# A change to a kernel

A Trainium2 kernel in Tile. Each change is traced through the code before it is run; then its result is given, and at the end why.

## The inputs

The reference program's inputs, by name, type and shape:

~~~text
x: float32 [6250, 128]
src: int32 [206250]
dst: int32 [206250]
edge_attr_128: float32 [206250, 128]
edge_attr_4: float32 [206250, 4]
edge_attr_8: float32 [206250, 8]
L0_gnn_W_l: float32 [128, 128]
L0_gnn_b_l: float32 [128]
L0_gnn_W_r: float32 [128, 128]
L0_gnn_b_r: float32 [128]
L0_gnn_W_e: float32 [128, 128]
L0_gnn_att: float32 [8, 16]
L0_gnn_b_att: float32 [128]
L0_gnn_W1: float32 [128, 512]
L0_gnn_b1: float32 [512]
L0_gnn_W2: float32 [512, 128]
L0_gnn_b2: float32 [128]
L0_gnn_g1: float32 [128]
L0_gnn_be1: float32 [128]
L0_gnn_g2: float32 [128]
L0_gnn_be2: float32 [128]
L1_gnn_W1_0e: float32 [32, 64]
L1_gnn_W1_1o: float32 [32, 64]
L1_gnn_W_mlp1: float32 [8, 64]
L1_gnn_W_mlp2: float32 [64, 64]
L1_gnn_Wp_00: float32 [64, 32]
L1_gnn_Wp_01: float32 [64, 32]
L1_gnn_Wp_10: float32 [64, 32]
L1_gnn_Wp_11: float32 [64, 32]
L1_gnn_W2_0e: float32 [64, 32]
L1_gnn_W2_1o: float32 [64, 32]
~~~

## The kernel

This version passes the check below. Parts that the changes do not touch are left out, as marked.

~~~python
import math
from contextlib import ExitStack
import concourse.bass as bass
import concourse.tile as tile
from concourse import mybir
from concourse._compat import with_exitstack
F32 = mybir.dt.float32
BF16 = mybir.dt.bfloat16
I32 = mybir.dt.int32
AF = mybir.ActivationFunctionType
OP = mybir.AluOpType
PSUM = bass.MemoryType.PSUM
DRAM = bass.MemoryType.DRAM
P = 128
D = 128
CH = 512
SUB = CH // P
LO = 64
# ... lines 19 to 26 left out
TU = 6
UE = TU * P
W = 32
H = 8
O = D // H
OW = O + 1
ZW = H * OW
G = 2
# ... lines 35 to 40 left out
def fast_sizes(n_nodes, n_edges):
    nt = -(-n_edges // P)
    nu = -(-nt // TU)
    up = -(-nu // P) * P
    return nu, up, -(-(n_nodes + 1) // P) * P
def fast_plan(n, e):
    nu, _, np_ = fast_sizes(n, e)
    nb = np_ // P
    cuts = [0, *range((nb - 1) % G or G, nb, G), nb]
    groups = [(b, c - b) for b, c in zip(cuts, cuts[1:])]
    done, need = [], [0] * nu
    for b, g in groups:
        q = min((b + g) * P / n, 1.0)
        u = min(nu - 1, int((q * e + SPREAD * math.sqrt(e * q * (1 - q))) / UE + 0.5))
        done.append(u)
# ... lines 56 to 58 left out
    left = nu - sum(head + tail)
    rest = (left % U,) if left % U else ()
    batches, u, end = [], 0, -2
    for m in head + rest + (U,) * (left // U) + tail:
        u += m
        end = max(u - 1, end + 2)
        batches.append((u - m, m, end))
    return groups, done, need, batches
END = object()
class Queue:
# ... lines 69 to 72 left out
    def step(self, u):
        n = len(self.groups)
        while self.next < min(n, self.first + self.lanes) and self.turns[self.next] <= u:
# ... lines 76 to 79 left out
        while self.first in self.ended:
            self.first += 1
    def rest(self):
        while self.first < len(self.groups):
            self.step(math.inf)
class Fast:
    def __init__(self, ctx, tc, n_nodes, n_edges, a, out):
# ... lines 87 to 90 left out
        self.NX = self.NP + W
        self.NT = self.NU * TU
# ... lines 93 to 99 left out
    def floats(self, pool, dx):
        df = pool.tile([P, UE + 2], F32, name="df")
        self.nc.scalar.activation(df, dx, AF.Copy)
        return df
    def prologue(self):
# ... lines 105 to 108 left out
        self.attb = keep.tile([P, TU // 2 * H, O], F32, name="fattb")
# ... lines 110 to 113 left out
        with tc.tile_pool(name="pro", bufs=1) as pro, tc.tile_pool(name="prow", bufs=3) as prow, \
                tc.tile_pool(name="prop", bufs=1, space=PSUM) as prop, tc.manual_schedule():
# ... lines 116 to 130 left out
            for j, df in enumerate([self.floats(prow, dx) for dx in dxs]):
# ... lines 132 to 137 left out
            nc.vector.tensor_scalar(bad[:, 2], bad[:, 2], float(W), None, op0=OP.is_ge)
# ... lines 139 to 147 left out
            for k in range(TU // 2):
                nc.vector.tensor_scalar(self.attb[:, k * H:(k + 1) * H], att.rearrange("p (h o) -> p h o", o=O),
                                        0.8, None, op0=OP.mult)
            nc.vector.tensor_scalar(att, att, 0.2, None, op0=OP.mult)
            for t, v in ((self.w3, pr), (self.b2, pb)):
                m = t.shape[1]
                hv = v.rearrange("p m (h o) -> p m h o", o=O)
                for i in range(m):
                    nc.vector.tensor_copy(t[:, i].rearrange("p (h o) -> p h o", o=OW)[:, :, :O], hv[:, i])
                nc.vector.tensor_mul(v, v, att[:, None, :].to_broadcast([P, m, D]))
                for i in range(m):
                    nc.vector.tensor_reduce(
                        t[:, i].rearrange("p (h o) -> p h o", o=OW)[:, :, O], hv[:, i],
                        axis=mybir.AxisListType.X, op=OP.add)
    def tables(self, acc, xlp):
        tc, nc, a, NU, UP, NP, NB, NX, NT = (
            self.tc, self.nc, self.a, self.NU, self.UP, self.NP, self.NB, self.NX, self.NT)
        J = UP // P
        keep, dram = self.fast, self.dram
        self.XL = dram.tile([NP, ZW], F32, name="fXL")
        self.XR = dram.tile([NX, 3, ZW], BF16, name="fXR")
        self.LB = dram.tile([UP, UE], BF16, name="fLB")
        self.NBG = dram.tile([UP, UE + 1], BF16, name="fNBG")
        self.HBG = dram.tile([UP, UE], BF16, name="fHBG")
        self.FEAT = dram.tile([NP, D], F32, name="fFEAT")
        self.BASE = dram.tile([NP, D], F32, name="fBASE")
        self.eps = keep.tile([P, 1], F32, name="feps")
        self.zero = keep.tile([P, 1, 1], F32, name="fzero")
        self.l = keep.tile([P, NU, TU], F32, name="fl")
        cst = keep.tile([P, a["consts"].shape[1]], F32, name="fcst")
        o = 0
        def c(w, rows=P):
            nonlocal o
# ... lines 181 to 187 stand in the diff
        with tc.tile_pool(name="tb1", bufs=1) as t1, tc.tile_pool(name="tb2", bufs=2) as t2, \
                tc.tile_pool(name="tbp", bufs=4, space=PSUM) as tp, \
                tc.tile_pool(name="trp", bufs=2, space=PSUM) as rp:
            xgs = []
            for u in range(min(RAW, NU)):
                xg = t1.tile([P, TU, D], F32, name="xg", bufs=RAW)
                for t in range(TU):
                    self.gather(xg[:, t, :], a["x"], u, t)
                xgs.append(xg)
            xts = []
            for i in range(0, NB, C):
                g = min(C, NB - i)
                xt = t1.tile([P, C * P], F32, name="xt", bufs=-(-NB // C))
                (nc.scalar if i else nc.sync).dma_start(xt[:, :g * P], a["xt"][:, i * P:(i + g) * P])
                xts += [xt[:, k * P:(k + 1) * P] for k in range(g)]
            nc.sync.dma_start(cst, a["consts"])
            rb = t1.tile([P, NU], I32, name="rb")
            nc.sync.dma_start(rb, raw(a["r0"], 0, [[0, P], [1, NU]]))
            nc.vector.memset(self.eps, 1e-5)
            nc.vector.memset(self.zero, 0.0)
            one = t1.tile([1, P], F32, name="one")
            nc.vector.memset(one, 1.0)
            def project(rows, which, bias=False):
                y = tp.tile([P, B, ZW], F32, name="y")
                g = len(rows)
                if bias:
                    nc.tensor.matmul(y[:, :g], one, self.b2[:1, which:which + 1].to_broadcast([1, g, ZW]),
                                     start=True, stop=False)
                for k, r in enumerate(rows):
                    nc.tensor.matmul(y[:, k], r, self.w3[:, which], start=not bias, stop=not bias or k == g - 1)
                return y[:, :g]
            def biased(to, y):
                nc.vector.tensor_add(to, y, self.b2[:, :1].to_broadcast([P, y.shape[1], ZW]))
# ... lines 221 to 237 left out
            nc.scalar.activation(acc, self.zero.to_broadcast([P, 2, NX]), AF.Copy)
# ... lines 239 to 248 left out
            for u, xg in enumerate(xgs):
                xgt = t1.tile([P, UE + 1], F32, name="cf")
                for t0 in range(0, TU, 3):
                    ps = rp.tile([P, 3 * P], F32, name="x")
                    for t in range(t0, t0 + 3):
                        nc.tensor.transpose(ps[:, (t - t0) * P:(t - t0 + 1) * P], xg[:, t], self.ident)
                    nc.scalar.activation(xgt[:, t0 * P:(t0 + 3) * P], ps, AF.Copy)
                xls[u] = xlp.tile([P, TU, ZW], F32, name="xl")
                for t in range(0, TU, B):
                    biased(xls[u][:, t:t + B], project([xgt[:, k * P:(k + 1) * P] for k in range(t, t + B)], 0))
            def parts(i):
# ... lines 260 to 263 left out
                nc.scalar.activation(pt[:, :, 0], y, AF.Copy)
                yield
                nc.vector.tensor_sub(tb, y, pt[:, :, 0])
                nc.scalar.activation(pt[:, :, 1], tb, AF.Copy)
# ... lines 268 to 271 left out
            def places(u):
                m = min(P, NU - u)
                dt = t1.tile([P, UE + 2], I32, name="dt")[:, :m * TU]
                nc.scalar.dma_start(dt, a["dstt"][:, u * TU:(u + m) * TU])
                for _ in range(WAIT):
                    yield
                nc.vector.tensor_tensor(self.l[:, u:u + m], dt.rearrange("p (u t) -> p u t", t=TU),
                                        rf[:, u:u + m, None].to_broadcast([P, m, TU]), op=OP.subtract)
            rf = t1.tile([P, NU], F32, name="rf")
            nc.vector.tensor_copy(rf, rb)
            zb = t1.tile([W, 3, ZW], BF16, name="zb")
            nc.vector.memset(zb, 0.0)
            nc.sync.dma_start(self.XR[NP:], zb)
            def orders():
                for j in range(1, J):
                    dx = self.edges(t1, j, nc.scalar)
                    for _ in range(WAIT):
                        yield
                    yield from order(j, dx)
            def all_places():
                for u in range(0, NU, P):
                    yield from places(u)
            rest = [orders(), all_places()]
            pieces = [parts(i) for i in range(0, NB, B)]
            n = len(pieces) + 2
            for k in range(n):
                for i in (k, k - 1, k - 2):
                    if 0 <= i < len(pieces):
                        next(pieces[i])
                for r in rest:
                    next(r, None)
            for r in rest:
                for _ in r:
                    pass
        return xls
    def gather(self, to, table, u, t):
        g = u * TU + t
        self.nc.gpsimd.indirect_dma_start(
# ... lines 310 to 316 stand in the diff
        return oh
    def attention(self, acc, xlp, xls):
        tc, nc, a, NU = self.tc, self.nc, self.a, self.NU
        with ExitStack() as st:
            def pool(n, b, **k):
                return st.enter_context(tc.tile_pool(name=n, bufs=b, **k))
            ld, wk, b1, b2 = pool("ld", 3), pool("wk", 2), pool("b1", 1), pool("b2", 2)
            zp, mp, xp = pool("zp", 3, space=PSUM), pool("mp", 2, space=PSUM), pool("xp", 1, space=PSUM)
            last = b1.tile([H, 1], F32, name="last0")
            nc.vector.memset(last, -BIG)
            of = {u: (b, u - v) for b, (v, m, _) in enumerate(self.batches) for u in range(v, v + m)}
            ohs, eas, zs, prs, lgs, ms, sbs, nds = {}, {}, {}, {}, {}, {}, {}, {}
            ws = {"last": (H, last)}
            def load(u):
                if u >= RAW:
                    xls[u] = xlp.tile([P, TU, ZW], F32, name="xl")
                    for t in range(TU):
                        self.gather(xls[u][:, t, :], self.XL, u, t)
                ea = ld.tile([P, UE], F32, name="ea")
                nc.sync.dma_start(ea, a["eat"][u])
                lb = ld.tile([3 * W, UE], BF16, name="lb")
                nc.sync.dma_start(lb, raw(self.LB, u * UE, [[0, 3 * W], [1, UE]]))
                r = nc.sync.value_load(self.r0[0:1, u:u + 1], min_val=0, max_val=self.n)
                xr = ld.tile([3 * W, ZW], BF16, name="xr")
                for i in range(3):
                    nc.sync.dma_start(xr[i * W:(i + 1) * W], self.XR[bass.ds(r, W), i, :])
                eas[u] = ea, lb, xr
            def places(u):
                oht = ohs[u] = wk.tile([3 * W, UE], BF16, name="oht")
                nc.vector.tensor_scalar(oht, eas[u][1], self.i96[:3 * W], None, op0=OP.is_equal)
            def terms(u, half):
                ea, _, xr = eas[u]
                xl, oht = xls[u], ohs[u]
# ... lines 350 to 355 left out
                if half == 0:
                    nc.tensor.matmul(z, self.ident, xl[:, :3, :].rearrange("p t f -> p (t f)"),
# ... lines 358 to 360 left out
            def linear(u):
                prs[u] = wk.tile([P, TU * H, OW], F32, name="pr")
                for k in range(2):
# ... lines 364 to 366 left out
                    nc.scalar.activation(prs[u][:, 3 * H * k:3 * H * (k + 1), O],
                                         z.rearrange("p (h o) -> p h o", o=OW)[:, :, O], AF.Copy)
            def parts(u):
                for k in range(2):
                    z = zs.pop((u, k)).rearrange("p (h o) -> p h o", o=OW)
                    nc.vector.scalar_tensor_tensor(prs[u][:, 3 * H * k:3 * H * (k + 1), :O], z[:, :, :O], 0.0,
                                                   self.attb, op0=OP.max, op1=OP.mult)
            def logits(u):
                b, i = of[u]
                if i == 0:
                    lgs[b] = b2.tile([P, TU, R8], F32, name="lg")
                nc.vector.tensor_reduce(lgs[b][:, :, i * H:(i + 1) * H],
                                        prs.pop(u).rearrange("p (t h) o -> p t h o", h=H),
                                        axis=mybir.AxisListType.X, op=OP.add)
            def rows(b):
                v, m, _ = self.batches[b]
                R = m * H
                nb = b1.tile([R8, UE + 1], BF16, name="nb")
                nc.sync.dma_start(nb[:R], raw(self.NBG, v * (UE + 1), [[UE + 1, m], [0, H], [1, UE + 1]]))
                hb = b1.tile([R8, UE], BF16, name="hb")
                nc.sync.dma_start(hb[:R], raw(self.HBG, v * UE, [[UE, m], [0, H], [1, UE]]))
                lgt = b1.tile([R8, UE], F32, name="lgt")
                for t0 in range(0, TU, 4):
                    n = min(4, TU - t0)
                    ps = mp.tile([R8, 512], F32, name="m")
                    for k in range(n):
                        nc.tensor.transpose(ps[:R, k * P:(k + 1) * P], lgs[b][:, t0 + k, :R], self.ident)
                    nc.scalar.activation(lgt[:R, t0 * P:(t0 + n) * P], ps[:R, :n * P], AF.Copy)
                ws[b] = R, nb, hb, lgt
            def peaks(b):
                R, nb, hb, lgt = ws[b]
                up = b2.tile([R8, UE], F32, name="up")
                h = UE // 2
                nc.vector.tensor_tensor_scan(up[:R, :h], nb[:R, :h], lgt[:R, :h], -BIG, op0=OP.add, op1=OP.max)
                nc.vector.tensor_tensor_scan(up[:R, h:], nb[:R, h:UE], lgt[:R, h:], up[:R, h - 1:h],
                                             op0=OP.add, op1=OP.max)
                pk = b1.tile([R8, UE], F32, name="pk")
                nc.vector.tensor_tensor_scan(pk[:R, h:][:, ::-1], nb[:R, h + 1:][:, ::-1], up[:R, h:][:, ::-1], -BIG,
                                             op0=OP.add, op1=OP.max)
                nc.vector.tensor_tensor_scan(pk[:R, :h][:, ::-1], nb[:R, 1:h + 1][:, ::-1], up[:R, :h][:, ::-1],
                                             pk[:R, h:h + 1], op0=OP.add, op1=OP.max)
                c_ps = mp.tile([R8, 1], F32, name="m")
                L, last = ws["last"]
                nc.tensor.matmul(c_ps[:R], self.ident[:L, L - H:L - H + R], last, start=True, stop=False)
                nc.tensor.matmul(c_ps[:R], self.sh1[:R, :R], up[:R, UE - 1:], start=False, stop=True)
                cr = b1.tile([R8, 1], F32, name="cr")
                nc.scalar.activation(cr[:R], c_ps[:R], AF.Copy)
                ws["last"] = R, up[:R, UE - 1:]
                ws[b] = R, hb, pk, cr
            def shifts(b):
                R, hb, pk, cr = ws[b]
                gd = b1.tile([R8, UE], F32, name="gd")
                for s in (slice(0, UE // 2), slice(UE // 2, UE)):
                    nc.vector.scalar_tensor_tensor(gd[:R, s], hb[:R, s], cr[:R], pk[:R, s], op0=OP.add, op1=OP.max)
                sc = b2.tile([R8, 1], F32, name="sc")
                nc.vector.tensor_scalar(sc[:R], cr[:R], gd[:R, 0:1], 0.0, op0=OP.subtract, op1=OP.min)
                nc.scalar.activation(sc[:R], sc[:R], AF.Exp)
                sd = b2.tile([R8, U], F32, name="sd")
                nc.scalar.activation(sd[:R], self.bmask[:R], AF.Copy, scale=sc[:R])
                ws[b] = R, gd, sd
            def weights(b):
                R, gd, sd = ws[b]
                lg = lgs.pop(b)
                ex = xp.tile([P, TU, R], F32, name="ex")
                nc.tensor.matmul(ex, self.ident, lg[:, :, :R], start=True, stop=False)
                for t in range(TU):
                    nc.tensor.matmul(ex[:, t, :], gd[:R, t * P:(t + 1) * P], self.negi[:R, :R],
                                     start=False, stop=(t == TU - 1))
                nc.scalar.activation(ex, ex, AF.Exp)
                for i in range(R // H):
                    xv = xls[self.batches[b][0] + i].rearrange("p t (h o) -> p t h o", o=OW)
                    nc.scalar.activation(xv[:, :, :, O], ex[:, :, i * H:(i + 1) * H], AF.Copy)
                s_ps = mp.tile([P, U], F32, name="m")
                nc.tensor.matmul(s_ps, self.e128[:R], sd[:R], start=True, stop=True)
                s = b2.tile([P, U], F32, name="s", bufs=3)
                nc.scalar.activation(s, s_ps, AF.Copy)
                ws[b] = ex, s
            def messages(u):
                b, i = of[u]
                xl = xls.pop(u)
                xv = xl.rearrange("p t (h o) -> p t h o", o=OW)[:, :, :, :O]
                for t in range(0, TU, 3):
                    v = xv[:, t:t + 3]
# ... lines 450 to 474 stand in the diff
                nc.vector.scalar_tensor_tensor(v, v, ws[b][1][:, i:i + 1], nds.pop(u), op0=OP.mult, op1=OP.add)
            when, due, begun, k = {}, {}, {}, -1
            for b, (v, m, end) in enumerate(self.batches):
                late = b < len(self.batches) - len(TAIL)
                begun[end + late] = b
                w = end + late + 2
                due[max(k, w), k < w] = b
                k = max(k + 1, w + late)
                for u in range(v, v + m):
                    busy = late and {k - 1, k - 2} & set(begun)
                    if len(when.get(k, ())) == (2 if k > NU - ENDING and not busy else 1):
                        k += 1
                    when.setdefault(k, []).append(u)
            AHEAD = 2
            for u in range(min(AHEAD, NU)):
                load(u)
# ... lines 491 to 498 stand in the diff
                    load(k + AHEAD)
                if k == 2:
# ... lines 501 to 508 stand in the diff
                    shifts(begun[k - 2])
                if (k, True) in due:
# ... lines 511 to 518 stand in the diff
                if k + AHEAD < NU:
                    places(k + AHEAD)
                if k < NU:
                    logits(k)
                for u, c in zip(got, cs):
                    collect(u, c)
                for u in now:
                    ohs[u] = self.one_hot(wk, u)
                    messages(u)
                if (k, False) in due:
                    weights(due[k, False])
                if k in begun:
                    rows(begun[k])
                if k > 1:
                    nodes.step(max(got, default=-1))
            nodes.rest()
    def moments(self, pool, v, g):
        nc = self.nc
        st = pool.tile([P, G, 6], F32, name="st")
        mv = pool.tile([P, G, 2], F32, name="mv")
        rs = pool.tile([P, G], F32, name="rs")
        for k in range(g):
            nc.vector.bn_stats(st[:, k, :], v[:, k, :])
        for k in range(g):
            nc.vector.bn_aggr(mv[:, k, :], st[:, k, :])
        nc.scalar.activation(rs[:, :g], mv[:, :g, 1], AF.Sqrt, bias=self.eps)
        return mv, rs
    def norm(self, v, g, mv, rs):
        nc = self.nc
        nc.vector.reciprocal(rs[:, :g], rs[:, :g])
# ... lines 549 to 551 left out
    def nodes(self, st, acc):
        tc, nc, a = self.tc, self.nc, self.a
        ident = self.ident
        nw, n1 = st.enter_context(tc.tile_pool(name="nw", bufs=1)), st.enter_context(tc.tile_pool(name="n1", bufs=2))
# ... lines 556 to 568 left out
        xl = nw.tile([P, lg, D], F32, name="xlast")
        nc.scalar.dma_start(xl, a["x"][lb * P:(lb + lg) * P].rearrange("(b p) f -> p b f", p=P))
        def group(b, g, lane):
# ... lines 572 to 574 left out
            def each(v):
                return v[:, None, :].to_broadcast([P, g, D])
            def columns(v):
                t_ps = psum(G * P)
                for k in range(g):
                    nc.tensor.transpose(t_ps[:, k * P:(k + 1) * P], v[:, k, :], ident)
                t = n1.tile([P, G * P], F32, name="vt")
                nc.scalar.activation(t[:, :g * P], t_ps[:, :g * P], AF.Copy)
                return t
            last = b == lb
            if last:
                xs = xl
            else:
                xs = n1.tile([P, G, D], F32, name="xs")
                nc.sync.dma_start(xs[:, :g], a["x"][blocks].rearrange("(b p) f -> p b f", p=P))
            n_ps = psum(G, D + H)
            for k in range(g):
                s = slice((b + k) * P, (b + k + 1) * P)
                nc.tensor.matmul(n_ps[:, k, D:], acc[:, 1, s], self.sel, start=True, stop=True)
                nc.tensor.transpose(n_ps[:, k, :D], acc[:, 0, s], ident)
            yield
            iv = n1.tile([P, G, H], F32, name="iv")
            nc.vector.tensor_scalar(iv[:, :g], n_ps[:, :g, D:], 1e-16, None, op0=OP.add)
            nc.vector.reciprocal(iv[:, :g], iv[:, :g])
            h = n1.tile([P, G, D], F32, name="h")
            nc.vector.tensor_mul(
                h[:, :g].rearrange("p g (h o) -> p g h o", o=O),
                n_ps[:, :g, :D].rearrange("p g (h o) -> p g h o", o=O),
                iv[:, :g, :, None].to_broadcast([P, g, H, O]))
# ... lines 604 to 617 left out
            gt = n1.tile([P, FF // P, G * P], F32, name="gt")
            for j in range(0, FF // P, 2):
                f_ps = psum(2, G * P)
# ... lines 621 to 628 left out
            y_ps = psum(G, D)
# ... lines 630 to 651 left out
            ft = n1.tile([P, G, D], F32, name="ft")
            s_ps = psum(G, 2 * D)
            for k in range(g):
                nc.tensor.matmul(s_ps[:, k, :], xt[:, k * P:(k + 1) * P], wfs, start=True, stop=True)
            nc.scalar.activation(ft[:, :g], s_ps[:, :g, :D], AF.Copy, scale=1.0 / math.sqrt(32.0))
# ... lines 657 to 663 left out
        return [group(b, g, f"n{i % 2}") for i, (b, g) in enumerate(self.groups)]
    def convolution(self):
        tc, nc, a, NU = self.tc, self.nc, self.a, self.NU
        NPR, CT, FB = -(-NU // 2), 2, 8
        PARTS = TU // CT
        with ExitStack() as st:
            def pool(n, b, **k):
                return st.enter_context(tc.tile_pool(name=n, bufs=b, **k))
            cw, ld, wk = pool("fcw", 1), pool("fcl", 3), pool("fck", 2)
# ... lines 673 to 675 left out
            at, xs, a4s = own_ps[:, :W], own_ps[:, 128:384], own_ps[:, 384:384 + 8 * TU]
            nc.vector.tensor_copy(at, self.iota)
# ... lines 678 to 688 left out
            fs, e8s, e4s, hs, h1s, ws, ms, os, ys, nds = ({} for _ in range(10))
            NQ = PARTS * NPR
            def units(p):
                return min(2, NU - 2 * p)
            def rows(p, c):
                return slice(2 * CT * c, 2 * CT * (c + 1), 3 - units(p)), slice(0, 2 * CT, 3 - units(p))
            def load(p):
# ... lines 696 to 701 left out
                e4s[p] = ld.tile([P, 2 * TU, 4], F32, name="e4", bufs=4)
                nc.sync.dma_start(e4s[p], a["e4t"][:, p * 2 * TU:(p + 1) * 2 * TU, :])
            def fetch(p):
                f = fs[p] = ld.tile([P, 2 * TU, D], F32, name="f", bufs=FB)
                for t in range(TU):
                    for i in range(units(p)):
                        self.gather(f[:, 2 * t + i, :], self.FEAT, 2 * p + i, t)
            def radial(p, k, half):
                (x, m), sc = (e8s[p], 1.0 / math.sqrt(8.0)) if k == 0 else ((h1s[p], m2), 1.0 / 8.0)
                if half == 0:
                    (h1s, hs)[k][p] = wk.tile([P, UE], F32, name=f"h{k}")
# ... lines 713 to 721 left out
            def scale(p, c):
                v = ms[p, c] = wk.tile([P, 2 * CT, 2 * D], F32, name="v", bufs=3)
                for t in range(CT):
                    for i in range(units(p)):
                        e = 2 * (c * CT + t) + i
                        nc.scalar.activation(v[:, 2 * t + i, :D], fs[p][:, e, :], AF.Copy,
                                             scale=e4s[p][:, e, 3:4])
            def products(p, c):
                all_, own = rows(p, c)
                m = units(p)
                n = m * CT
                f, w, v = fs[p][:, all_], ws.pop((p, c))[:, own], ms[p, c][:, own]
                oh = os[p, c] = wk.tile([P, CT, 2, W], F32, name="oh")
                nc.vector.tensor_tensor(
                    oh[:, :, :m],
                    self.l[:, 2 * p:2 * p + m, c * CT:(c + 1) * CT].rearrange("p u t -> p t u")[:, :, :, None]
                    .to_broadcast([P, CT, m, W]),
                    at[:, None, None, :].to_broadcast([P, CT, m, W]), op=OP.is_equal)
# ... lines 740 to 742 left out
                def three(x):
                    return x[:, :, None, :].to_broadcast([P, n, 3, 32])
# ... lines 745 to 749 left out
                y = wk.tile([P, 2 * CT, 3, 32], F32, name="y")[:, own]
                nc.vector.tensor_mul(y, vector, a4[:, all_, :3, None].to_broadcast([P, n, 3, 32]))
                r = wk.tile([P, 2 * CT, 32], F32, name="r")[:, own]
# ... lines 753 to 755 left out
                nc.vector.tensor_mul(parts(v[:, :, D:D + 96]), three(x),
                                     e4s[p][:, all_, :3, None].to_broadcast([P, n, 3, 32]))
                nc.vector.tensor_mul(v[:, :, D + 96:], w[:, :, 96:], r)
            def sums(p, c):
                v, oh = ms.pop((p, c)), os.pop((p, c))
                if c == 0:
                    ys[p] = yp.tile([P, 512], F32, name="y_ps")
                for t in range(CT):
                    for i in range(units(p)):
                        q = 2 * i + t
                        nc.tensor.matmul(ys[p][q * W:(q + 1) * W, :2 * D], oh[:, t, i], v[:, 2 * t + i],
                                         start=(c == 0), stop=(c == PARTS - 1))
            def settle(p):
                R = units(p) * 2 * W
                y = wk.tile([P, 2 * D], F32, name="yc")
                nc.scalar.activation(y[:R], ys.pop(p)[:R, :2 * D], AF.Copy)
                ys[p] = y[:R]
            def sum_up(p):
                y, m = ys.pop(p), units(p)
                nd = nds[p] = np_.tile([P, G, D], F32, name="ps")
                for j in range(2):
                    nc.tensor.matmul(nd[:, j, :m * W], y[:, j * D:(j + 1) * D], self.s2[:m * 2 * W, :m * W],
                                     start=True, stop=True)
            def collect(p):
                nd = nds.pop(p)
                for i in range(units(p)):
                    u = 2 * p + i
                    r = nc.vector.value_load(self.r0[0:1, u:u + 1], min_val=0, max_val=self.n)
                    v = acc[:, :, bass.ds(r, W)]
                    nc.vector.tensor_add(v, v, nd[:, :, i * W:(i + 1) * W])
# ... lines 786 to 795 left out
            for q in range(NQ + PARTS):
# ... lines 797 to 801 left out
                if c == 1 and p:
                    sum_up(p - 1)
# ... lines 804 to 806 left out
                if 0 < q <= NQ:
                    sums((q - 1) // PARTS, (q - 1) % PARTS)
# ... lines 809 to 821 left out
    def finish(self, st, yp, acc):
# ... lines 823 to 827 left out
        def group(b, g):
            blocks = slice(b * P, (b + g) * P)
            v = f2.tile([P, G, D], F32, name="v")
            nc.sync.dma_start(v[:, :g], self.BASE[blocks].rearrange("(b p) f -> p b f", p=P))
            yield
            ps = yp.tile([P, G, D], F32, name="ps")
# ... lines 834 to 849 left out
    def run(self):
        tc, nc = self.tc, self.nc
        with tc.tile_pool(name="frun", bufs=1) as self.fast, tc.manual_schedule():
            with tc.tile_pool(name="xla", bufs=1) as xla, tc.tile_pool(name="xlp", bufs=19) as xlp:
# ... lines 854 to 863 left out
):
    nc = tc.nc
    EP = src.shape[0] * src.shape[1]
    T = EP // P
    NCK = EP // CH
    NP = x.shape[0]
    NB = NP // P
    NH = NP // LO
    G = max(g for g in range(1, 14) if T % g == 0)
    NG = T // G
    const = ctx.enter_context(tc.tile_pool(name="const", bufs=1))
# ... lines 875 to 882 left out
    END = dram.tile([NH, LO], I32, name="END")
    HAS = dram.tile([NH, LO], F32, name="HAS")
# ... lines 885 to 888 left out
    nc.gpsimd.iota(jp, pattern=[[1, P]], base=0, channel_multiplier=-1)
    ident = const.tile([P, P], F32, name="ident")
    nc.vector.tensor_scalar(ident, jp, 0.0, None, op0=OP.is_equal)
# ... lines 892 to 895 left out
    with tc.tile_pool(name="tab", bufs=1) as tab, tc.tile_pool(name="tabw", bufs=3) as tabw, \
            tc.tile_pool(name="tabp", bufs=2, space=PSUM) as tabp:
# ... lines 898 to 902 left out
        for b, g in group_sizes(2):
            xt_ps = tabp.tile([P, 2, P], F32, name="xt_ps")
            for k in range(g):
                nc.tensor.transpose(xt_ps[:, k, :], x_sb[:, b + k, :], ident)
            xt = tabw.tile([P, 2, P], F32, name="xt")
            nc.scalar.activation(xt[:, :g], xt_ps[:, :g], AF.Copy)
# ... lines 909 to 911 left out
            for s in range(2):
                nc.vector.tensor_add(
                    xlr[:, s, b:b + g, :], y_ps[:, :g, s * D:(s + 1) * D],
                    blr[:, None, s * D:(s + 1) * D].to_broadcast([P, g, D]))
        nc.sync.dma_start(XL.rearrange("(p b) f -> p b f", b=NB), xlr[:, 0])
        nc.sync.dma_start(XR.rearrange("(p b) f -> p b f", b=NB), xlr[:, 1])
    with tc.tile_pool(name="srt", bufs=1) as srt, tc.tile_pool(name="srtw", bufs=2) as srtw:
        jf = srt.tile([P, P], F32, name="jf")
        nc.gpsimd.iota(jf, pattern=[[1, P]], base=0, channel_multiplier=0,
                       allow_small_or_imprecise_dtypes=True)
        identb = srt.tile([P, P], BF16, name="identb")
        nc.vector.tensor_copy(identb, ident)
        before = srt.tile([P, P], F32, name="before")
        nc.vector.tensor_scalar(before, jp, 0.0, None, op0=OP.is_lt)
        after = srt.tile([P, P], F32, name="after")
        nc.vector.tensor_scalar(after, jp, 0.0, None, op0=OP.is_gt)
        rec = srt.tile([P, T, 4], I32, name="rec")
        dst_i = srt.tile([P, T], I32, name="dst_i")
        src_i = srt.tile([P, T], I32, name="src_i")
        nc.sync.dma_start(dst_i, dst)
        nc.scalar.dma_start(src_i, src)
        eid = srt.tile([P, T], I32, name="eid")
        nc.gpsimd.iota(eid, pattern=[[1, T]], base=0, channel_multiplier=T)
        nc.vector.tensor_scalar(rec[:, :, 0], eid, float(n_edges - 1), None, op0=OP.min)
        nc.vector.tensor_copy(rec[:, :, 1], src_i)
        nc.vector.tensor_copy(rec[:, :, 2], dst_i)
        nc.vector.memset(rec[:, :, 3], 0)
        lo_i = srt.tile([P, T], I32, name="lo_i")
        nc.vector.tensor_scalar(lo_i, dst_i, LO - 1, None, op0=OP.bitwise_and)
        dst_f = srt.tile([P, T], F32, name="dst_f")
        nc.vector.tensor_copy(dst_f, dst_i)
        lo_f = srt.tile([P, T], F32, name="lo_f")
        nc.vector.tensor_copy(lo_f, lo_i)
        hi_f = srt.tile([P, T], F32, name="hi_f")
# ... lines 946 to 952 stand in the diff
            ol = srtw.tile([P, G, LO], BF16, name="ol")
            nc.vector.tensor_tensor(
                ol, lo_f[:, t:t + G, None].to_broadcast([P, G, LO]),
                jf[:, None, :LO].to_broadcast([P, G, LO]), op=OP.is_equal)
            return oh, ol
        with tc.tile_pool(name="cntp", bufs=1, space=PSUM) as cntp:
            cnt_ps = cntp.tile([NH, LO], F32, name="cnt_ps")
            for g in range(NG):
                oh, ol = one_hots(g * G)
                for k in range(G):
                    t = g * G + k
                    nc.tensor.matmul(cnt_ps, oh[:, k, :], ol[:, k, :],
                                     start=(t == 0), stop=(t == T - 1))
            cnt = srt.tile([NH, LO], F32, name="cnt")
            nc.vector.tensor_copy(cnt, cnt_ps)
            zeros = srt.tile([NH, LO], F32, name="zeros")
            nc.vector.memset(zeros, 0.0)
            upto = srt.tile([NH, LO], F32, name="upto")
            nc.vector.tensor_tensor_scan(upto, cnt, zeros, 0.0, op0=OP.add, op1=OP.add)
            off_ps = cntp.tile([NH, 1], F32, name="off_ps")
            nc.tensor.matmul(off_ps, after[:NH, :NH], upto[:, LO - 1:LO], start=True, stop=True)
            off = srt.tile([NH, 1], F32, name="off")
            nc.vector.tensor_copy(off, off_ps)
        start = srtw.tile([NH, LO], F32, name="start", bufs=3)
        nc.vector.scalar_tensor_tensor(start, upto, off, cnt, op0=OP.add, op1=OP.subtract)
        end_f = srt.tile([NH, LO], F32, name="end_f")
        nc.vector.tensor_scalar(end_f, upto, off, -1.0, op0=OP.add, op1=OP.add)
        end_i = srt.tile([NH, LO], I32, name="end_i")
        nc.vector.tensor_scalar(end_i, end_f, 0.0, None, op0=OP.max)
        has_f = srt.tile([NH, LO], F32, name="has_f")
# ... lines 983 to 985 left out
        with tc.tile_pool(name="rnkp", bufs=2, space=PSUM) as rnkp:
            for g in range(NG):
                oh, ol = one_hots(g * G)
                at = srtw.tile([P, 2, G], F32, name="at")
                for k in range(G):
                    t = g * G + k
                    oht_ps = rnkp.tile([NH, P], BF16, name="oht_ps")
                    nc.tensor.transpose(oht_ps, oh[:, k, :], identb)
                    oht = srtw.tile([NH, P], F32, name="oht")
                    nc.scalar.activation(oht, oht_ps, AF.Copy)
                    look = rnkp.tile([P, LO], F32, name="look")
                    nc.tensor.matmul(look, oht, start, start=True, stop=True)
                    same = rnkp.tile([P, P], F32, name="same")
                    nc.tensor.transpose(same, dst_f[:, t:t + 1].to_broadcast([P, P]), ident)
                    more = rnkp.tile([NH, LO], F32, name="more")
                    nc.tensor.matmul(more, oh[:, k, :], ol[:, k, :], start=True, stop=True)
                    junk = srtw.tile([P, P], F32, name="junk")
                    nc.vector.scalar_tensor_tensor(
                        junk, same, dst_f[:, t:t + 1], before, op0=OP.is_equal, op1=OP.mult,
                        accum_out=at[:, 0, k:k + 1])
                    junk2 = srtw.tile([P, LO], F32, name="junk2")
# ... lines 1007 to 1009 left out
                    if t < T - 1:
                        moved = srtw.tile([NH, LO], F32, name="start", bufs=3)
                        nc.vector.tensor_add(moved, start, more)
                        start = moved
                pos = srtw.tile([P, G], I32, name="pos")
                nc.vector.tensor_add(pos, at[:, 0, :], at[:, 1, :])
                p_of = srtw.tile([P, G], I32, name="p_of")
                nc.vector.tensor_scalar(p_of, pos, P - 1, None, op0=OP.bitwise_and)
                t_of = srtw.tile([P, G], I32, name="t_of")
                nc.vector.tensor_scalar(t_of, pos, 7, None, op0=OP.logical_shift_right)
                row = srtw.tile([P, G], I32, name="row")
                nc.vector.scalar_tensor_tensor(row, p_of, float(T), t_of, op0=OP.mult, op1=OP.add)
                for k in range(G):
                    st = nc.gpsimd.indirect_dma_start(
                        out=REC, out_offset=bass.IndirectOffsetOnAxis(ap=row[:, k:k + 1], axis=0),
                        in_=rec[:, g * G + k, :], in_offset=None)
# ... lines 1026 to 1034 left out
    with tc.tile_pool(name="flg", bufs=1) as flg, tc.tile_pool(name="flgw", bufs=3) as flgw, \
            tc.tile_pool(name="flgp", bufs=2, space=PSUM) as flgp:
# ... lines 1037 to 1039 left out
        for t in range(0, T, P):
            w = min(P, T - t)
            here_ps = flgp.tile([P, P], F32, name="here_ps")
            nc.tensor.transpose(here_ps[:w], dst_s[:, t + 1:t + 1 + w], ident)
            prev_ps = flgp.tile([P, P], F32, name="prev_ps")
            nc.tensor.transpose(prev_ps[:w], dst_s[:, t:t + w], ident)
# ... lines 1046 to 1060 left out
    def store_rows(o_ps, o_sb, scaled, table, c, scale):
        for s in range(SUB):
            nc.tensor.transpose(o_ps[:, s, :], scaled[:, s * P:(s + 1) * P], ident)
        nc.scalar.activation(o_sb, o_ps, AF.Copy, scale=scale)
        nc.sync.dma_start(
            table[c * CH:(c + 1) * CH, :].rearrange("(s p) f -> p s f", p=P), o_sb)
    with tc.tile_pool(name="gw", bufs=1) as gw, tc.tile_pool(name="g3", bufs=3) as g3, \
            tc.tile_pool(name="g2", bufs=2) as g2, tc.tile_pool(name="gp", bufs=1, space=PSUM) as gp:
# ... lines 1069 to 1075 left out
        for c in range(NCK):
            ea = g3.tile([P, SUB, EW], F32, name="ea")
            xl = g3.tile([P, SUB, D], F32, name="xl")
            xr = g3.tile([P, SUB, D], F32, name="xr")
            for s in range(SUB):
                gather(ea[:, s, :], edges, idx[:, c * SUB + s, 0:1])
                gather(xl[:, s, :], XL, idx[:, c * SUB + s, 1:2])
# ... lines 1083 to 1088 left out
            for s in range(SUB):
                nc.tensor.transpose(eat_ps[:, s * P:(s + 1) * P], ea[:, s, :D], ident)
                nc.tensor.transpose(e16_ps[:, s * P:(s + 1) * P], ea[:, s, D:], ident)
                nc.tensor.transpose(xlt[:, s * P:(s + 1) * P], xl[:, s, :], ident)
            eat = g2.tile([P, CH], F32, name="eat")
            nc.scalar.activation(eat, eat_ps, AF.Copy)
            e16 = g2.tile([EX, CH], F32, name="e16")
            nc.scalar.activation(e16, e16_ps, AF.Copy)
# ... lines 1097 to 1099 left out
            for s in range(SUB):
                nc.tensor.matmul(m_ps[:, s * P:(s + 1) * P], xl[:, s, :], ident, start=False, stop=False)
                nc.tensor.matmul(m_ps[:, s * P:(s + 1) * P], xr[:, s, :], ident, start=False,
                                 stop=(s == SUB - 1))
            mm = g2.tile([P, CH], F32, name="mm")
            nc.scalar.activation(mm, m_ps, AF.Copy)
# ... lines 1106 to 1129 left out
            at = g2.tile([P, CH], F32, name="at")
# ... lines 1131 to 1150 left out
    with tc.tile_pool(name="nw", bufs=1) as nw, tc.tile_pool(name="n2", bufs=2) as n2, \
            tc.tile_pool(name="np", bufs=2, space=PSUM) as npp:
# ... lines 1153 to 1164 left out
        def each(v, g):
            return v[:, None, :].to_broadcast([P, g, D])
        def columns(v, g, name):
            t_ps = npp.tile([P, 4 * P], F32, name="t_ps")
            for k in range(g):
                nc.tensor.transpose(t_ps[:, k * P:(k + 1) * P], v[:, k, :], ident)
            t = n2.tile([P, 4 * P], F32, name=name)
            nc.scalar.activation(t[:, :g * P], t_ps[:, :g * P], AF.Copy)
            return t
        for b, g in group_sizes(4):
# ... lines 1175 to 1211 left out
            for k in range(0, g, 2):
# ... lines 1213 to 1218 left out
                nc.scalar.activation(feat[:, a:a + n, :], s_ps[:, :n, :D], AF.Copy,
                                     scale=1.0 / math.sqrt(32.0))
                nc.scalar.activation(own[:, a:a + n, :], s_ps[:, :n, D:], AF.Copy,
                                     scale=math.cos(math.pi / 8.0) / math.sqrt(32.0))
        nc.sync.dma_start(FEAT.rearrange("(p b) f -> p b f", b=NB), feat)
    with tc.tile_pool(name="cw", bufs=1) as cw, tc.tile_pool(name="c3", bufs=3) as c3, \
            tc.tile_pool(name="c2", bufs=2) as c2, tc.tile_pool(name="cp", bufs=1, space=PSUM) as cp:
# ... lines 1226 to 1243 left out
        for c in range(NCK):
# ... lines 1245 to 1249 left out
            av = c3.tile([P, CH], F32, name="av")
            nc.sync.dma_start(av, raw(E16, c * EX * CH, [[0, P // 4], [CH, 4], [1, CH]]))
# ... lines 1252 to 1268 left out
            for s in range(SUB):
                nc.tensor.transpose(ft[:, s * P:(s + 1) * P], fr[:, s, :], ident)
            fa = c2.tile([P, CH], F32, name="fa")
            nc.vector.tensor_mul(fa, ft, av)
# ... lines 1273 to 1278 left out
            nc.vector.tensor_mul(gb, sc_ps, av)
# ... lines 1280 to 1289 left out
    with tc.tile_pool(name="f2", bufs=2) as f2:
# ... lines 1291 to 1297 left out
            for k in range(g):
                nc.vector.scalar_tensor_tensor(v[:, k, :], agg[:, k, :], has_sb[:, b + k:b + k + 1],
                                               v[:, k, :], op0=OP.mult, op1=OP.add)
            y = f2.tile([P, 4, D], F32, name="y")
            norm(f2, y, v, g)
            nc.sync.dma_start(o[:, b:b + g, :], y[:, :g, :])
def _fast_layout(a, g, q):
    import numpy as np
    f = np.float32
    n, e = a["x"].shape[0], a["src"].shape[0]
    NU, UP, NP = fast_sizes(n, e)
    EP = NU * UE
    def padded(v, size, fill):
        return np.concatenate([v, np.full((size - len(v),) + v.shape[1:], fill, v.dtype)])
    dst = padded(a["dst"], EP, n)
    more = np.repeat(np.arange(n + 1, n + 1 + UP - NU), UE).astype(dst.dtype)
    dstf = np.concatenate([np.full(1, -1, dst.dtype), dst, more, np.full(1, 2 * n + UP, dst.dtype)])
    x = padded(a["x"], NP, 0)
    ea = padded(a["edge_attr_128"], EP, 0).reshape(NU, UE, D).transpose(0, 2, 1)
    pairs = -(-NU // 2)
    e8 = padded(a["edge_attr_8"], pairs * 2 * UE, 0).reshape(pairs, 2, UE, 8)
    e8 = e8.transpose(0, 1, 3, 2).reshape(pairs, 16, UE)
    e4 = padded(a["edge_attr_4"], pairs * 2 * UE, 0).reshape(pairs, 2, TU, P, 4).transpose(3, 0, 2, 1, 4)
    e4 = e4.reshape(P, -1, 4)[:, :, [1, 2, 3, 0]]
    p = np.arange(P)
    k = np.arange(R8)
    def same(r, c):
        m = np.zeros((P, len(c)), f)
        m[:len(r)] = r[:, None] == c[None]
        return m
# ... lines 1328 to 1334 stand in the diff
        same(p, np.arange(H) * O),
        (p % W)[:, None].astype(f),
        same(p // (2 * W) * W + p % W, np.arange(2 * W))], axis=1)
    u = np.arange(32)
    outer = [u] + [32 + u * 3 + i for i in range(3)]
    inner = [c * 32 + u for c in range(4)]
    wfs = np.zeros((D, 2 * D), f)
    w2ab = np.zeros((D, 2, D), f)
    for c in range(4):
        w1 = q["W1_0e"] if c == 0 else q["W1_1o"]
        wfs[np.ix_(outer[c], inner[c])] = w1[:, :32]
        wfs[np.ix_(outer[c], D + outer[c])] = w1[:, 32:]
        w2 = q["W2_0e"] if c == 0 else q["W2_1o"]
        first, second = (w2[:32], w2[32:]) if c == 0 else (w2[32:], w2[:32])
        w2ab[inner[c][:, None], 0, outer[c][None]] = first
        w2ab[inner[(c + 3) % 4][:, None], 1, outer[c][None]] = second
    m1 = np.zeros((P, EB, P), f)
    m2 = np.zeros((P, P), f)
    for i in range(2):
        for k in range(EB):
            m1[k * 16 + i * 8:k * 16 + i * 8 + 8, k, i * 64:i * 64 + 64] = q["W_mlp1"]
        m2[i * 64:i * 64 + 64, i * 64:i * 64 + 64] = q["W_mlp2"]
    wq = np.zeros((P, 2 * D), f)
    for i in range(2):
        wq[i * 64:i * 64 + 64, i * D:(i + 1) * D] = np.concatenate(
            [q["Wp_00"], q["Wp_01"], q["Wp_10"], q["Wp_11"]], axis=1)
    arrays = {
        "consts": consts,
        "r0": dst[::UE][None],
        "need": np.array(fast_plan(n, e)[2], np.int32)[None],
# ... lines 1365 to 1386 left out
def _layout(inputs):
# ... lines 1388 to 1391 left out
    slots = -(-e // CH) * CH
# ... lines 1393 to 1407 left out
    u = np.arange(32)
# ... lines 1409 to 1475 left out
~~~

## The check

Each version is built for the chip and then run in the instruction-level simulator with its race detector on. The run must end, and the outputs must be finite and agree with the reference within bounds. A version can fail by a data race, a semaphore race, a deadlock, NaN or inf, wrong values, a read of memory that it has not written, or a refusal by the build. The simulator fills memory that was never written with NaN and refuses most reads of bytes that still belong to an earlier tile. Tile gives a tile its slot at its first write; tiles of one tag take their slots in the order in which the code first writes them, while other ready work may be reordered; a deadlock over slots is found when the kernel is built.

## Change 1, to the kernel above

~~~diff
--- before.py
+++ after.py
@@ -181,7 +181,7 @@
             v = cst[:rows, o:o + w]
             o += w
             return v
-        self.ident, self.iota, self.s4 = c(P), c(W), c(W)
+        self.ident, self.iota = c(P), c(W)
         self.e128, self.sh1, self.negi = c(P, R8), c(R8, R8), c(R8, R8)
         self.bmask, self.sel, self.i96, self.s2 = c(U, R8), c(H), c(1), c(2 * W)
         C, B, WAIT, PT = 7, 3, 3, 4
@@ -310,7 +310,7 @@
             out=to, out_offset=None, in_=table,
             in_offset=bass.IndirectOffsetOnAxis(ap=self.src[:, g:g + 1], axis=0))
     def one_hot(self, pool, u):
-        oh = pool.tile([P, TU, W], F32, name="oh")
+        oh = pool.tile([P, TU, W], F32, name="oh", bufs=4)
         self.nc.vector.tensor_tensor(
             oh, self.l[:, u, :, None].to_broadcast([P, TU, W]),
             self.iota[:, None, :].to_broadcast([P, TU, W]), op=OP.is_equal)
@@ -450,25 +450,29 @@
                     nc.vector.tensor_mul(
                         v, v, ws[b][0][:, t:t + 3, i * H:(i + 1) * H, None].to_broadcast([P, 3, H, O]))
                 ms[u] = xl, ohs.pop(u)
-            def sums(u):
-                xl, oh = ms.pop(u)
+            def sums(units):
+                R = len(units) * 2 * W
                 ag = mp.tile([P, ZW], F32, name="m")
-                for t in range(TU):
-                    q = t % 4
-                    nc.tensor.matmul(ag[q * W:(q + 1) * W], oh[:, t, :], xl[:, t, :],
-                                     start=(t < 4), stop=(t + 4 >= TU))
-                sb = sbs[u] = wk.tile([P, 2, D], F32, name="sb")
-                av = ag.rearrange("p (h o) -> p h o", o=OW)
-                nc.scalar.activation(sb[:, 0].rearrange("p (h o) -> p h o", o=O), av[:, :, :O], AF.Copy)
-                nc.scalar.activation(sb[:, 1].rearrange("p (h o) -> p h o", o=O),
-                                     av[:, :, O:].to_broadcast([P, H, O]), AF.Copy)
+                for i, u in enumerate(units):
+                    xl, oh = ms.pop(u)
+                    for t in range(TU):
+                        q = 2 * i + t % 2
+                        nc.tensor.matmul(ag[q * W:(q + 1) * W], oh[:, t, :], xl[:, t, :],
+                                         start=(t < 2), stop=(t + 2 >= TU))
+                sb = sbs[units] = wk.tile([P, 2, D], F32, name="sb")
+                av = ag[:R].rearrange("p (h o) -> p h o", o=OW)
+                nc.scalar.activation(sb[:R, 0].rearrange("p (h o) -> p h o", o=O), av[:, :, :O], AF.Copy)
+                nc.scalar.activation(sb[:R, 1].rearrange("p (h o) -> p h o", o=O),
+                                     av[:, :, O:].to_broadcast([R, H, O]), AF.Copy)
             def sum_up(units):
-                nd = mp.tile([P, 2, 2, W], F32, name="m")
+                m = len(units)
+                nd = mp.tile([P, 2, 2 * W], F32, name="m")
+                sb = sbs.pop(units)
+                for j in range(2):
+                    nc.tensor.matmul(nd[:, j, :m * W], sb[:m * 2 * W, j], self.s2[:m * 2 * W, :m * W],
+                                     start=True, stop=True)
                 for i, u in enumerate(units):
-                    sb = sbs.pop(u)
-                    for j in range(2):
-                        nc.tensor.matmul(nd[:, i, j], sb[:, j], self.s4, start=True, stop=True)
-                    nds[u] = nd[:, i]
+                    nds[u] = nd[:, :, i * W:(i + 1) * W]
             def collect(u, c):
                 b, i = of[u]
                 v = acc[:, :, bass.ds(c, W)]
@@ -491,8 +495,16 @@
                 places(u)
             for half in range(2):
                 terms(0, half)
+            left, pairs = [], {}
+            for k in range(max(when) + 1):
+                left += when.get(k, [])
+                while len(left) > (k < max(when)):
+                    pairs.setdefault(k, []).append(tuple(left[:2]))
+                    left = left[2:]
             for k in range(max(when) + 4):
-                now, sums_of, ups_of, got = (when.get(k - i, []) for i in range(4))
+                now = when.get(k, [])
+                sums_of, ups_of, got = (pairs.get(k - i, []) for i in range(1, 4))
+                got = [u for units in got for u in units]
                 if k < NU:
                     linear(k)
                 if k + AHEAD < NU:
@@ -501,8 +513,8 @@
                     nodes = Queue(self.nodes(st, acc), self.done, 2)
                 if k + 1 < NU:
                     terms(k + 1, 0)
-                if ups_of:
-                    sum_up(ups_of)
+                for units in ups_of:
+                    sum_up(units)
                 if k + 1 < NU:
                     terms(k + 1, 1)
                 if k - 2 in begun:
@@ -511,8 +523,8 @@
                     weights(due[k, True])
                 if k - 1 in begun:
                     peaks(begun[k - 1])
-                for u in sums_of:
-                    sums(u)
+                for units in sums_of:
+                    sums(units)
                 cs = [nc.vector.value_load(self.r0[0:1, u:u + 1], min_val=0, max_val=self.n) for u in got]
                 if k < NU:
                     parts(k)
@@ -946,7 +958,7 @@
         nc.vector.tensor_sub(hi_f, dst_f, lo_f)
         nc.vector.tensor_scalar(hi_f, hi_f, 1.0 / LO, None, op0=OP.mult)
         def one_hots(t):
-            oh = srtw.tile([P, G, NH], BF16, name="oh")
+            oh = srtw.tile([P, G, NH], BF16, name="oh", bufs=4)
             nc.vector.tensor_tensor(
                 oh, hi_f[:, t:t + G, None].to_broadcast([P, G, NH]),
                 jf[:, None, :NH].to_broadcast([P, G, NH]), op=OP.is_equal)
@@ -1328,7 +1340,6 @@
     consts = np.concatenate([
         same(p, p),
         np.tile(np.arange(W, dtype=f), (P, 1)),
-        same(p % W, np.arange(W)),
         same(k % H, p // O),
         same(k + H, k),
         -same(k, k), same(k // H, np.arange(U)),
~~~

### Trace

1. Hunks in order.
- `self.ident, self.iota = c(P), c(W)` drops the 32-column `s4`; the last hunk drops `same(p % W, np.arange(W))`.
- `one_hot`: tag `oh` gets 4 slots (attention's `wk`).
- `sums(units)`: one PSUM tile `m` and one `sb` per pair, quadrant `2 * i + t % 2`.
- `sum_up(units)`: `nd` becomes [P, 2, 2W], contracted with `self.s2`.
- A loop builds `pairs`; the main loop takes sums, ups and got from it at delays 1, 2 and 3.
- The call sites of `sum_up` and `sums` iterate over pairs.
- `one_hots` of the slow path: `oh` gets 4 slots in `srtw`.

2. Are the constants still aligned? `c` reads columns in turn: ident 128, iota 32, then `e128`. The array now stacks `same(p, p)`, the arange tile, then `same(k % H, p // O)`. Both sides lost the third block of 32, and `cst` takes its width from `a["consts"].shape[1]`. The only printed use of `self.s4` was in the old `sum_up`; some lines are left out, so an unseen use cannot be excluded, but none is printed.

3. Pairing by hand. With `when` giving one unit a step: step 9 gives left=[0], 1 > 1 is false; step 10 gives [0,1], pair (0,1) filed at 10; step 11 leaves [2]; step 12 files (2,3). Where a step gives two and one is left over, left is 3, one pair is filed and one unit remains. At `max(when)` the bound is 0, so [a,b,c] files (a,b) and (c,). The main loop ends at max+3, where `pairs.get(k - 3)` returns the final pairs, so every unit is collected. `when` never holds more than two units a step, from `(2 if ... else 1)`.

4. `sums((0,1))`. Unit 0 (i=0): t=0,2,4 go to q=0 and t=1,3,5 to q=1. Unit 1: q=2 and 3. `start=(t < 2)` is true once for each quadrant, and stop for t=4,5. Could a start erase another group? By the Trainium skill's PSUM page a first matmul clears bits of the bank only in the quadrants it writes, and each output is exactly one quadrant of 32 partitions. Groups in different quadrants are independent. The operands cover all 128 rows, so these are column tiles of one row tile; the different-row-tile hazard does not arise. ZW=136 fp32 is 544 bytes, inside a bank.

5. A single last unit: R=64, quadrants 0 and 1 are written. `av = ag[:R]` and `sb[:R]` limit both copies to 64 partitions, and the broadcast is [R, H, O]. `sum_up` reads `sb[:64, j]`. No unwritten partition is read.

6. Numbers in `sum_up`. `s2` is `same(p // (2 * W) * W + p % W, np.arange(2 * W))`: partitions 0..31 and 32..63 map to columns 0..31, partitions 64..127 to 32..63. So unit i's two partial sums land in columns i*32..i*32+31. For m=1, `s2[:64, :32]` suffices. Output is 128 partitions by m*32 columns; `nds[u] = nd[:, :, i*W:(i+1)*W]` is [P, 2, W], matching `acc[:, :, bass.ds(c, W)]`. j=1's start clears bits, not data, so j=0's finished values remain.

7. Do the `oh` slots suffice? A unit's tile lives from `one_hot` at its step to `sums` one step after its pair closes, and `sums` stands before `one_hot` in the step. Worst case: one left over, two more arrive (3 live); next step `sums` frees two, two more arrive (3 again). Four slots are not exceeded. The tile `oht` has another tag.

8. `m` has two slots. `nd` is written at step K and read by `collect` at K+1, after that step's `sum_up`, `peaks` and `sums` in code. Is there a cycle? At K+1 the new `nd` takes the second slot, and `ag` must await the older `nd`'s collect. That collect on VectorE needs `parts`, `logits` and earlier results, not the blocked `ag`. Last steps: with two final pairs at max+2, `nd` for (a,b), `nd` for (c,) and the preceding pair's `nd` want two slots; the third awaits the preceding pair's collect, for which the sum already stands. With (a,b) and (c,) at max+1, the second `ag` waits only for ScalarE's copies of the first. No cycle follows.

9. `sb` has 2 slots: two final `sb` are written at max+1 after `sum_up` has read the preceding one. It closes.

10. `xl` now lives longer; does the load wait on a later sum? At step k the load writes unit k+2, replacing unit k-15-2 = k-17 of 19 slots. U is left out, but `ex` as one matmul of 6*R columns bounds R at 80, so U is at most 10. A unit's step is at most u+11 (one or two more where `end + 2` binds). The first of a pair waits one step more, so its sum falls near u+13, up to about u+15, before u+17. A unit left over at the end of a short batch waits for the first of the next batch, near (u+1)+11, with its sum at u+13. It closes.

11. `s` has three slots and is read in `collect`, which pairing can delay into the next batch's first step plus 3. Could `weights(b+3)` block on it? A leftover of batch b is collected 3 steps after batch b+1's first unit. Two dense two-unit batches at steps 20 and 21 put `weights(b+3)` at 21 and the collect at 23. The ScalarE copy into `s` then waits, but `sb` for that pair is copied at 21 before it, and `messages` needs `ex`, whose Exp precedes it. A cycle would need work that the collect waits for to stand behind that copy; batch ends are at least 2 apart by `end + 2`, and `TAIL` is left out. Unlikely, not fully closed.

12. Order of results. `got` is flattened in unit order, so `max(got)` reaches the node queue only after those collects. `cs` loads at most three values in a step, against two before. `nodes.rest()` follows the final collects.

13. Space. `oh` grows by 2 * 768 = 1536 bytes in attention, the constants shrink by 128. The slow path's `oh` grows by 4*G*NH bytes a partition, at most 6656. Neither total can be formed from the printed lines.

14. Weighing. The arithmetic, quadrants, single-unit tail and slot lifetimes hold. What remains is step 11's possible slot cycle and the unseen space total. The riskiest new access is the ScalarE read of `ag` when a pair has one unit, closed by `av = ag[:R]...`. The forecast is a pass, with a deadlock over slots as the likeliest alternative.

Verdict before the run: it passes the check (chance of passing: 77 in 100).

### Result

The version passed the check.

## Why change 1 passed

A near version deadlocked:

~~~text
DeadlockException: Deadlock detected!
Tile xl_24822 (needed by I-24825, InstDMACopy from kernel.py::309) is waiting for a slot of tag 'xl' (without tag= or offset=, a tile's tag is its name) of pool 'xlp' (bufs=19); all of that tag's slots are held by xl_22904, xl_22994, xl_23129, xl_23206, xl_23317, xl_23391, xl_23501, xl_23570, xl_23701, xl_23790, xl_23930, xl_24009, xl_24115, xl_24192, xl_24303, xl_24381, xl_24511, xl_24603, xl_24723.
Tile oh_24366 (needed by I-24367, InstTensorTensor from kernel.py::314) is waiting for a slot of tag 'oh' (without tag= or offset=, a tile's tag is its name) of pool 'wk' (bufs=2); all of that tag's slots are held by oh_24284, oh_24362.
[cut]
~~~

From that version to this one:

~~~diff
--- before.py
+++ after.py
@@ -311,5 +311,5 @@
             in_offset=bass.IndirectOffsetOnAxis(ap=self.src[:, g:g + 1], axis=0))
     def one_hot(self, pool, u):
-        oh = pool.tile([P, TU, W], F32, name="oh")
+        oh = pool.tile([P, TU, W], F32, name="oh", bufs=4)
         self.nc.vector.tensor_tensor(
             oh, self.l[:, u, :, None].to_broadcast([P, TU, W]),
@@ -959,5 +959,5 @@
         nc.vector.tensor_scalar(hi_f, hi_f, 1.0 / LO, None, op0=OP.mult)
         def one_hots(t):
-            oh = srtw.tile([P, G, NH], BF16, name="oh")
+            oh = srtw.tile([P, G, NH], BF16, name="oh", bufs=4)
             nc.vector.tensor_tensor(
                 oh, hi_f[:, t:t + G, None].to_broadcast([P, G, NH]),
~~~

The weak place is the lifetime of `oh`. A unit's tile is written by `one_hot` in its own step, but its reader `sums` now waits until the unit's pair is filed, and runs one step later. When one unit is left over and `when` gives two more, three tiles are live before that `sums` stands in the code. `bufs=4` covers this.

In the near version `wk` gave `oh` two slots, and the build stopped with oh_24366 waiting while oh_24284 and oh_24362 held both. The ids 24362 and 24366 leave room for one `is_equal` and the two `tensor_mul` of `messages`. That fits two units of one step, with oh_24284 the likely leftover.

The rest of the cycle is likely this: the blocked VectorE write stands before the next step's `parts`, and the TensorE work that would release the slots is behind `terms`, whose `z` slots (`zp` has 3) need that `parts`. The lines that allocate `z` are left out. The xl_24822 wait is likely a consequence.

The deciding count comes from the code, and the message confirms it: three live `oh` tiles wanted two slots. An excess alone only makes the write wait, as with `m` in step 8; it is a deadlock when the release in turn waits on that write. In the kernel before the change each unit was summed one step after its `one_hot`, so no leftover existed and two slots held.

On a chip. No chip run of this version is shown, and a pass in the simulator leaves that open.

The trace in hindsight. The forecast was right. Step 7 decided it: it counted a leftover plus two arrivals as three live tiles and set four slots against them, and the near version's message agrees. Step 8 named two kinds of `m` tile and did not walk those of `rows`, `peaks` and `weights`, so its close was incomplete. Step 11 rested on the left-out `TAIL` and stayed open, and step 13 could form no space total. The pass settles both doubts for the tested sizes: no slot cycle over `s`, and the build found space. Whether three `oh` slots would do was not run.

To carry over. When a change makes a tile's last reader wait for a partner, count the tiles of that tag live at the worst arrival pattern, here one leftover plus two in one step, and compare it with the tag's slots.
